# A change to a kernel

A Trainium2 kernel in Tile for eight cores. Each change is traced through the code before it is run; then its result is given, and at the end why.

## The reference

~~~python
import numpy as np
import jax
import jax.numpy as jnp
def _softmax(x, axis=-1):
    return jax.nn.softmax(x, axis=axis)
def _gelu(x):
    return jax.nn.gelu(x, approximate=True)
def _silu(x):
    return jax.nn.silu(x)
def _sigmoid(x):
    return jax.nn.sigmoid(x)
def _layernorm(x, axis=-1, eps=1e-5):
    m = jnp.mean(x, axis=axis, keepdims=True)
    v = jnp.var(x, axis=axis, keepdims=True)
    return (x - m) / jnp.sqrt(v + eps)
def _scatter_add(tgt, idx, src, axis=0):
    return tgt.at[idx].add(src)
def _segment_sum(src, seg, n):
    return jax.ops.segment_sum(src, seg, n)
kernel_name = 'mk_conv_seq_d1_conv_nchw256_4bc06a'
def setup_float32(seed: int = 0):
    np.random.seed(seed)
    _w = jnp.asarray
    def _rec_inputs():
        import jax
        import jax.numpy as jnp
        _gk = jax.random.key(0)
        x = 7.22e-05 + 1 * jax.random.normal(jax.random.fold_in(_gk, 1), (32, 256, 32, 32), jnp.float32)
        return x
    x = _rec_inputs()
    def _L0_conv_setup():
        import jax, jax.numpy as jnp
        import numpy as np
        T_FRAME = 8
        BN_EPS = 1e-05
        def _conv1x1(x_flat, w, b):
            return jnp.einsum('oc,ncp->nop', w, x_flat) + b[None, :, None]
        key = jax.random.key(0)
        ks = jax.random.split(key, 9)
        N, C, H, W = (32, 256, 32, 32)
        scale = 1.0 / np.sqrt(C)
        return {'x': jax.random.normal(ks[0], (N, C, H, W), dtype=jnp.float32), 'w1': jax.random.normal(ks[1], (C, C), dtype=jnp.float32) * scale, 'b1': jax.random.normal(ks[2], (C,), dtype=jnp.float32) * 0.01, 'w2': jax.random.normal(ks[3], (C, C), dtype=jnp.float32) * scale, 'b2': jax.random.normal(ks[4], (C,), dtype=jnp.float32) * 0.01, 'w0': jax.random.normal(ks[5], (C, C), dtype=jnp.float32) * scale, 'b0': jax.random.normal(ks[6], (C,), dtype=jnp.float32) * 0.01, 'gamma': jax.random.normal(ks[7], (C,), dtype=jnp.float32) * 0.1 + 1.0, 'beta': jax.random.normal(ks[8], (C,), dtype=jnp.float32) * 0.01}
    _L0_conv_all = _L0_conv_setup()
    _L0_conv_in = {k: v for k, v in _L0_conv_all.items() if k in ('w1', 'b1', 'w2', 'b2', 'w0', 'b0', 'gamma', 'beta', )}
    del _L0_conv_all
    return {
        "x": x,
        "L0_conv_w1": _L0_conv_in["w1"],
        "L0_conv_b1": _L0_conv_in["b1"],
        "L0_conv_w2": _L0_conv_in["w2"],
        "L0_conv_b2": _L0_conv_in["b2"],
        "L0_conv_w0": _L0_conv_in["w0"],
        "L0_conv_b0": _L0_conv_in["b0"],
        "L0_conv_gamma": _L0_conv_in["gamma"],
        "L0_conv_beta": _L0_conv_in["beta"],
    }
def reference_float32(x, L0_conv_w1, L0_conv_b1, L0_conv_w2, L0_conv_b2, L0_conv_w0, L0_conv_b0, L0_conv_gamma, L0_conv_beta):
    import jax
    import jax.numpy as jnp
    def _L0_conv_ref(x, w1, b1, w2, b2, w0, b0, gamma, beta):
        import jax, jax.numpy as jnp
        import numpy as np
        T_FRAME = 8
        BN_EPS = 1e-05
        def _conv1x1(x_flat, w, b):
            return jnp.einsum('oc,ncp->nop', w, x_flat) + b[None, :, None]
        N, C, H, W = x.shape
        T = T_FRAME
        V = N // T
        xv = x.reshape(V, T, C, H, W)
        x1 = jnp.concatenate([xv[:, :1], xv[:, :-1]], axis=1)
        x2 = jnp.concatenate([x1[:, :1], x1[:, :-1]], axis=1)
        HW = H * W
        xf = x.reshape(N, C, HW)
        x1f = x1.reshape(N, C, HW)
        x2f = x2.reshape(N, C, HW)
        phi1 = _conv1x1(x1f, w1, b1)
        phi2 = _conv1x1(x2f, w2, b2)
        phi0 = _conv1x1(xf, w0, b0)
        scores = jnp.einsum('nca,ncb->nab', phi1, phi2) * C ** (-0.5)
        attn = jax.nn.softmax(scores, axis=2)
        out = jnp.einsum('ntg,ncg->nct', attn, phi0)
        out = out.reshape(N, C, H, W)
        mean = jnp.mean(out, axis=(0, 2, 3), keepdims=True)
        var = jnp.var(out, axis=(0, 2, 3), keepdims=True)
        out = (out - mean) * jax.lax.rsqrt(var + BN_EPS)
        out = out * gamma[None, :, None, None] + beta[None, :, None, None]
        return x + out
    def _gn(v, G=32, eps=1e-5):
        B_, C_, H_, W_ = v.shape
        g = v.reshape(B_, G, C_ // G, H_, W_)
        m = jnp.mean(g, axis=(2, 3, 4), keepdims=True)
        s = jnp.var(g, axis=(2, 3, 4), keepdims=True)
        return ((g - m) / jnp.sqrt(s + eps)).reshape(v.shape)
    def _ln_c(v, eps=1e-6):
        m = jnp.mean(v, axis=1, keepdims=True)
        s = jnp.var(v, axis=1, keepdims=True)
        return (v - m) / jnp.sqrt(s + eps)
    def _ln_t(v, eps=1e-5):
        m = jnp.mean(v, axis=-1, keepdims=True)
        s = jnp.var(v, axis=-1, keepdims=True)
        return (v - m) / jnp.sqrt(s + eps)
    def _to_tokens(v):
        B_, C_, H_, W_ = v.shape
        return v.reshape(B_, C_, H_ * W_).transpose(0, 2, 1)
    def _from_tokens(t, like):
        B_, C_, H_, W_ = like.shape
        return t.transpose(0, 2, 1).reshape(B_, C_, H_, W_)
    x = _L0_conv_ref(x, L0_conv_w1, L0_conv_b1, L0_conv_w2, L0_conv_b2, L0_conv_w0, L0_conv_b0, L0_conv_gamma, L0_conv_beta)
    return x
_drawn_inputs = setup_float32
def setup_float32(seed=0):
    import zlib
    import numpy as np
    out = dict(_drawn_inputs(seed))
    spreads = {}
    factors = {'L0_conv_b1': 8.0, 'L0_conv_b2': 8.0, 'L0_conv_b0': 8.0, 'L0_conv_beta': 8.0}
    for name, (base, spread) in spreads.items():
        noise = np.random.default_rng([zlib.crc32(name.encode()), seed]).standard_normal(out[name].shape)
        drawn = base * np.exp(spread * noise) if base else spread * noise
        out[name] = jnp.asarray(drawn.astype(out[name].dtype))
    for name, factor in factors.items():
        out[name] = (out[name] * factor).astype(out[name].dtype)
    return out
def setup_inputs():
    return {k: jnp.asarray(v).astype(jnp.bfloat16) for k, v in setup_float32(0).items()}
def reference(**inputs):
    out = reference_float32(**{k: v.astype(jnp.float32) for k, v in inputs.items()})
    return jax.tree.map(lambda v: v.astype(jnp.bfloat16), out)
~~~

## The kernel

This version passes the check below.

~~~python
import contextlib
from concourse import bass, mybir
from concourse.libnrt import PhysicalAddress, logical_to_physical_core_id
from concourse.kernels.custom_comms.operand import get_peer_info
from concourse.masks import make_identity
BF = mybir.dt.bfloat16
F32 = mybir.dt.float32
F32R = mybir.dt.float32r
ET = mybir.EngineType
ACT = mybir.ActivationFunctionType
ALU = mybir.AluOpType
AX = mybir.AxisListType
P = 128
T = 8
NTOT = 32 * 1024
EPS = 1e-5
GROUP = [list(range(8))]
def input_shard_spec():
    return {"x": (("core_a", "core_b"), None, None, None)}
def route_to_rank0(arm):
    lg0 = arm.logical - arm.logical % 8
    p0 = PhysicalAddress.from_phys(
        logical_to_physical_core_id(lg0, arm.node_id_4, trn_type="TRN2"), node_id=arm.node_id_4)
    return get_peer_info(arm.pa, p0)
def kernel(tc, ins, outs):
    nc = tc.nc
    with contextlib.ExitStack() as es:
        es.enter_context(tc.manual_schedule(engines={ET.PE, ET.Activation, ET.DVE, ET.SP}))
        body(tc, nc, ins, outs, es)
def body(tc, nc, ins, outs, es):
    out = outs[0]
    x = ins["x"]
    pid = nc.sync.partition_id()
    h = pid % 2
    xv = x.rearrange("f (c p) y z -> f p c (y z)", p=P)
    keep = es.enter_context(tc.sbuf_pool(name="keep", bufs=1))
    ps = es.enter_context(tc.psum_pool(name="ps", bufs=1))
    psx = [tc.psum_pool(name="ps0", bufs=1)]
    psx.append(psx[0].__enter__())
    def S_tile(name):
        return ps.tile([P, 2, 512], F32, name=name, tag="S", bufs=2)
    def S3_tile(name):
        return psx[1].tile([P, 2, 512], F32, name=name, tag="S3", bufs=1)
    def u_tile(name, dt=F32, n=512):
        return ps.tile([P, n], dt, name=name, tag="u", bufs=2)
    def x_tile(name, n=512):
        return psx[1].tile([P, n], F32, name=name, tag="x", bufs=2)
    w1 = keep.tile([P, 2, 256], BF, name="w1")
    w2 = keep.tile([P, 2, 256], BF, name="w2")
    w0 = keep.tile([P, 2, 256], BF, name="w0")
    xin = keep.tile([P, 2, T, 1024], BF, name="xin")
    vb = keep.tile([2, P], BF, name="vb")
    vecs = keep.tile([4, P], BF, name="vecs")
    def load_x(f):
        nc.sync.dma_start(out=xin[:, :, f, 0:512], in_=xv[f][:, :, bass.ds(h * 512, 512)])
        nc.sync.dma_start(out=xin[:, :, f, 512:1024], in_=xv[f][:, :, bass.ds(512 - h * 512, 512)])
    def row(nm):
        return ins[nm].rearrange("(o p) -> o p", p=P)
    nc.scalar.dma_start(out=w1[:], in_=ins["L0_conv_w1"].rearrange("(o p) c -> p o c", p=P))
    nc.gpsimd.dma_start(out=w2[:], in_=ins["L0_conv_w2"].rearrange("(o p) c -> p o c", p=P))
    load_x(0)
    nc.sync.dma_start(out=w0[:], in_=ins["L0_conv_w0"].rearrange("(o p) c -> p o c", p=P))
    nc.scalar.dma_start(out=vb[:], in_=row("L0_conv_b1"))
    nc.gpsimd.dma_start(out=vecs[0:2, :], in_=row("L0_conv_gamma"))
    nc.gpsimd.dma_start(out=vecs[2:4, :], in_=row("L0_conv_beta"))
    ident = keep.tile([P, P], BF, name="ident")
    make_identity(nc, ident[:])
    junk = keep.tile([P, 512], BF, name="junk")
    nc.vector.memset(junk[:], 0.0)
    warm = S3_tile("warm")
    def warm_pe(n):
        for _ in range(n):
            nc.tensor.matmul(warm[:, 0, :], lhsT=junk[:, 0:P], rhs=junk[:], start=True, stop=True)
    warm_pe(6)
    z = keep.tile([P, T, 2, 512], BF, name="z")
    stat = keep.tile([P, 4, T], F32, name="stat")
    pkt = keep.tile([P, 2, 4], F32, name="pkt")
    nmax = keep.tile([P, 28], F32, name="nmax")
    Lsum = keep.tile([P, 28], F32, name="Lsum")
    Rall = keep.tile([P, 28], F32, name="Rall")
    p1 = tc.sbuf_pool(name="p1", bufs=1)
    p1e = p1.__enter__()
    pe = tc.sbuf_pool(name="pE", bufs=4)
    pE = pe.__enter__()
    xT = p1e.tile([P, T, 8, 256], BF, name="xT")
    nhalf = keep.tile([P, 2], F32, name="nhalf")
    nc.gpsimd.memset(nhalf[:], -0.5)
    def tr_x(f):
        for c in range(2):
            nc.sync.dma_start_transpose(out=xT[:, f, :, c * P:(c + 1) * P], in_=xin[:, c, f, :])
    load_x(1)
    tr_x(0)
    load_x(2)
    tr_x(1)
    m_sb = keep.tile([P, 2, 256], BF, name="m_sb")
    r_sb = keep.tile([P, 2], F32, name="r_sb")
    w0T = keep.tile([P, 2, 256], BF, name="w0T")
    vcol = keep.tile([P, 4], F32, name="vcol")
    b1c = keep.tile([P, 2], BF, name="b1c")
    attn = [(0, 0)] + [(t - 1, t - 2) for t in range(2, T)]
    a_of = [0, 0] + list(range(1, 7))
    qs, ETs, Us = {}, {}, {}
    late = []
    def do_q(i, banks=None, on_act=False):
        f1 = attn[i][0]
        qs[i] = pE.tile([P, 2, 512], BF, name=f"q{i}", tag="q", bufs=3)
        ETs[i] = pE.tile([P, 8, 512], BF, name=f"ET{i}", tag="ET")
        if banks is None:
            banks = [x_tile(f"qp{i}_{half}")[:] for half in range(2)]
        for half in range(2):
            for kh in range(2):
                nc.tensor.matmul(banks[half], lhsT=m_sb[:, kh, half * P:(half + 1) * P], rhs=xin[:, kh, f1, 0:512],
                                 start=kh == 0, stop=kh == 1)
        if on_act:
            nc.scalar.activation(qs[i][:, 0, :], banks[0], ACT.Identity, bias=r_sb[:, 0:1])
        else:
            nc.vector.tensor_scalar(qs[i][:, 0, :], banks[0], r_sb[:, 0:1], None, ALU.add)
        nc.scalar.activation(qs[i][:, 1, :], banks[1], ACT.Identity, bias=r_sb[:, 1:2])
    def flush():
        while late:
            late.pop(0)()
    def do_S(i, tb, tile=S_tile, on_pool=False):
        f2 = attn[i][1]
        sp = tile(f"sp{i}_{tb}")
        k = i * 4 + tb
        for kh in range(2):
            for n in range(2):
                nc.tensor.matmul(sp[:, n, :], lhsT=qs[i][:, kh, tb * P:(tb + 1) * P],
                                 rhs=xin[:, kh, f2, n * 512:(n + 1) * 512], start=kh == 0, stop=kh == 1)
        nc.vector.tensor_reduce(nmax[:, k:k + 1], sp[:], AX.XY, ALU.max, negate=True)
        flush()
        E = pE.tile([P, 1024], BF, name=f"E{i}_{tb}", tag="E", bufs=8)
        nc.scalar.activation(E[:], sp[:].rearrange("p n t -> p (n t)"), ACT.Exp, bias=nmax[:, k:k + 1],
                             accum_out=Lsum[:, k:k + 1])
        def norm():
            nc.vector.reciprocal(Rall[:, k:k + 1], Lsum[:, k:k + 1])
            if on_pool:
                nc.gpsimd.tensor_scalar(E[:], E[:], Rall[:, k:k + 1], 1.0, ALU.mult, ALU.mult)
            else:
                nc.vector.tensor_scalar(E[:], E[:], Rall[:, k:k + 1], None, ALU.mult)
            nc.sync.dma_start_transpose(out=ETs[i][:, :, tb * P:(tb + 1) * P], in_=E[:])
        late.append(norm)
    ups = {}
    def do_U(f, c, part):
        if part == 0:
            ups[f, c] = u_tile(f"up{f}_{c}")
        if f not in Us:
            Us[f] = keep.tile([P, 2, 512], BF, name=f"U{f}", tag="U", bufs=2)
        up = ups[f, c]
        for j in range(4 * part, 4 * part + 4):
            nc.tensor.matmul(up[:], lhsT=xT[:, f, j, c * P:(c + 1) * P], rhs=ETs[a_of[f]][:, j, :],
                             start=j == 0, stop=j == 7)
        if part == 1:
            nc.vector.tensor_copy(Us[f][:, c, :], up[:])
    squares = []
    def do_Z(f):
        zp = [x_tile(f"zp{f}_{o}") for o in range(2)]
        for o in range(2):
            for c in range(2):
                nc.tensor.matmul(zp[o][:], lhsT=w0T[:, c, o * P:(o + 1) * P], rhs=Us[f][:, c, :],
                                 start=c == 0, stop=c == 1)
        for o in range(2):
            nc.scalar.activation(z[:, f, o, :], zp[o][:], ACT.Identity, accum_out=stat[:, o, f:f + 1])
            squares.append((f, o))
    def square():
        f, o = squares.pop(0)
        sq = keep.tile([P, 512], BF, name=f"sq{f}_{o}", tag="sq", bufs=1)
        nc.scalar.activation(sq[:], z[:, f, o, :], ACT.Square, accum_out=stat[:, 2 + o, f:f + 1])
    vp = u_tile("vp", BF, 1024)
    nc.tensor.transpose(vp[:, 0:2], vb[:], ident[0:2, 0:2])
    nc.vector.tensor_copy(b1c[:], vp[:, 0:2])
    mp = [S_tile(f"mp{mh}") for mh in range(2)]
    for mh in range(2):
        for oh in range(2):
            nc.tensor.matmul(mp[mh][:, 0, 0:256], lhsT=w1[:, oh, mh * P:(mh + 1) * P], rhs=w2[:, oh, :],
                             start=oh == 0, stop=oh == 1)
    nc.vector.tensor_scalar(m_sb[:, 0, :], mp[0][:, 0, 0:256], 1.0 / 16, None, ALU.mult)
    nc.scalar.activation(m_sb[:, 1, :], mp[1][:, 0, 0:256], ACT.Identity, scale=1.0 / 16)
    rp = u_tile("rp")
    for mh in range(2):
        for oh in range(2):
            nc.tensor.matmul(rp[:, mh:mh + 1], lhsT=w2[:, oh, mh * P:(mh + 1) * P], rhs=b1c[:, oh:oh + 1],
                             start=oh == 0, stop=oh == 1)
    nc.vector.tensor_scalar(r_sb[:], rp[:, 0:2], 1.0 / 16, None, ALU.mult)
    do_q(0, [u_tile("q0a")[:], u_tile("q0b")[:]])
    wp = S3_tile("wp")[:, 0, :].bitcast(BF)
    for c in range(2):
        for o in range(2):
            nc.tensor.transpose(wp[:, c * 256 + o * P:c * 256 + (o + 1) * P], w0[:, o, c * P:(c + 1) * P], ident[:])
    nc.tensor.transpose(wp[:, 512:516], vecs[:], ident[0:4, 0:4])
    nc.vector.tensor_copy(w0T[:], wp[:, 0:512].rearrange("p (c o) -> p c o", c=2))
    nc.vector.tensor_copy(vcol[:], wp[:, 512:516])
    do_S(0, 0, S_tile, True)
    do_S(0, 1, S_tile, True)
    do_q(1, [u_tile("q1a")[:], u_tile("q1b")[:]], on_act=True)
    do_S(0, 2, S3_tile, True)
    do_S(0, 3, S_tile)
    do_q(2, [u_tile("q2a")[:], u_tile("q2b")[:]], on_act=True)
    do_S(1, 0, S_tile, True)
    do_S(1, 1, S3_tile, True)
    load_x(3)
    do_S(1, 2, S_tile, True)
    do_S(1, 3, S_tile, True)
    tr_x(2)
    psx[0].__exit__(None, None, None)
    psx[:] = [tc.psum_pool(name="ps1", bufs=1)]
    psx.append(psx[0].__enter__())
    n = 0
    for unit in range(4 * T - 4):
        f, c, part = unit // 4, unit // 2 % 2, unit % 2
        do_U(f, c, part)
        if f > 0 and unit % 4 == 0:
            do_Z(f - 1)
        if unit % 4 == 2 and f < 4:
            do_q(f + 3)
        if n < 20 and unit >= 1.05 * n:
            do_S(2 + n // 4, n % 4)
            n += 1
        else:
            flush()
        if unit % 4 == 0 and f + 3 < T:
            tr_x(f + 3)
        if unit % 4 == 2 and f + 4 < T:
            load_x(f + 4)
        if f > 0 and unit % 4 in (1, 2):
            square()
    fl = T - 1
    Us[fl] = keep.tile([P, 2, 512], BF, name=f"U{fl}", tag="U", bufs=2)
    ul = {}
    rows = [slice(0, 384), slice(384, 512)]
    def U_part(th, c):
        t = rows[th]
        up = ul[th, c] = u_tile(f"upl{th}_{c}", n=t.stop - t.start)
        for j in range(8):
            nc.tensor.matmul(up[:], lhsT=xT[:, fl, j, c * P:(c + 1) * P], rhs=ETs[a_of[fl]][:, j, t],
                             start=j == 0, stop=j == 7)
        nc.vector.tensor_copy(Us[fl][:, c, t], up[:])
    def Z_part(th):
        t = rows[th]
        n = t.stop - t.start
        zp = [x_tile(f"zpl{th}_{o}", n=n) for o in range(2)]
        for c in range(2):
            for o in range(2):
                nc.tensor.matmul(zp[o][:], lhsT=w0T[:, c, o * P:(o + 1) * P], rhs=Us[fl][:, c, t],
                                 start=c == 0, stop=c == 1)
        acc = [stat[:, i, fl:fl + 1] if th == 0 else pkt[:, 1, i:i + 1] for i in range(4)]
        zs = [z[:, fl, o, t] for o in range(2)]
        sq = [keep.tile([P, n], BF, name=f"sql{th}_{o}", tag=f"sql{th}{o}") for o in range(2)]
        nc.scalar.activation(zs[0], zp[0][:], ACT.Identity, accum_out=acc[0])
        nc.vector.tensor_scalar(zs[1], zp[1][:], 1.0, None, ALU.mult, ALU.add, accum_out=acc[1])
        nc.scalar.activation(sq[0][:], zs[0], ACT.Square, accum_out=acc[2])
        nc.vector.scalar_tensor_tensor(sq[1][:], zs[1], 1.0, zs[1], ALU.mult, ALU.mult, accum_out=acc[3])
    U_part(0, 0)
    do_Z(fl - 1)
    U_part(0, 1)
    square()
    square()
    U_part(1, 0)
    Z_part(0)
    U_part(1, 1)
    nc.vector.tensor_reduce(pkt[:, 0, :], stat[:], AX.X, ALU.add)
    pe.__exit__(None, None, None)
    p1.__exit__(None, None, None)
    tail = es.enter_context(tc.sbuf_pool(name="tail", bufs=1))
    recv = [tail.tile([P, T, 2, 512], BF, name=f"recv{r}") for r in range(1, 8)]
    Z_part(1)
    psx[0].__exit__(None, None, None)
    gath = keep.tile([P, 16, 4], F32, name="gath")
    zpool = keep
    zout = z
    ov = out.rearrange("(v t) (h p) y x -> v t p h (y x)", v=4, h=2)
    with tc.collective(replica_groups=GROUP, shared_outs=[gath[:]] + [r[:] for r in recv], sems=T + 2) as cc:
        inc = cc.remote_dma_broadcast_einops(gath[:].rearrange("p (r a) k -> p r (a k)", a=2), pkt[:].rearrange("p a k -> p (a k)"), remote_sem=cc.sems[T + 1], repeat="R p f -> S p R f")
        cc.wait_inc(cc.sems[T + 1], inc, acquire=[gath[:]])
        sm = keep.tile([P, 16], F32, name="sm")
        st, m2, var, rstd, a, b, mg = sm[:, 0:4], *(sm[:, 4 + 2 * i:6 + 2 * i] for i in range(6))
        nc.vector.tensor_reduce(st, gath[:].rearrange("p r k -> p k r"), AX.X, ALU.add)
        nc.vector.scalar_tensor_tensor(m2, st[:, 0:2], 1.0 / (NTOT * NTOT), st[:, 0:2], ALU.mult, ALU.mult)
        nc.vector.scalar_tensor_tensor(var, st[:, 2:4], 1.0 / NTOT, m2, ALU.mult, ALU.subtract)
        nc.vector.tensor_scalar(var, var, 0.0, EPS, ALU.max, ALU.add)
        nc.gpsimd.tensor_tensor(rstd, var, nhalf[:], ALU.pow)
        nc.vector.scalar_tensor_tensor(mg, st[:, 0:2], 1.0 / NTOT, vcol[:, 0:2], ALU.mult, ALU.mult)
        nc.vector.tensor_tensor(mg, mg, rstd, ALU.mult)
        nc.vector.tensor_tensor(b, vcol[:, 2:4], mg, ALU.subtract)
        nc.vector.tensor_tensor(a, rstd, vcol[:, 0:2], ALU.mult)
        def on_dve(zt, f, o):
            nc.vector.tensor_scalar(zt[:, o, :], z[:, f, o, :], a[:, o:o + 1], b[:, o:o + 1], ALU.mult, ALU.add)
        def on_act(zt, f, o):
            nc.scalar.activation(zt[:, o, :], z[:, f, o, :], ACT.Identity, bias=b[:, o:o + 1], scale=a[:, o:o + 1])
        zts = {}
        def scale(f):
            zt = zts[f] = keep.tile([P, 2, 512], BF, name=f"zt{f}", tag="zt", bufs=4)
            on_act(zt, f, 1 if f == 0 else 0)
            if f in (1, 2, 3):
                nc.gpsimd.tensor_scalar(zt[:, 1, :], z[:, f, 1, :], a[:, 1:2], b[:, 1:2], ALU.mult, ALU.add)
            else:
                on_dve(zt, f, 0 if f == 0 else 1)
        def add(f, o=slice(0, 2)):
            nc.vector.tensor_tensor(zout[:, f, o], zts[f][:, o], xin[:, o, f, 0:512], ALU.add)
        scale(0)
        add(0, slice(0, 1))
        scale(1)
        add(0, slice(1, 2))
        for f in range(1, T):
            if f + 1 < T:
                scale(f + 1)
            add(f)
        def sem_of(r, k):
            return cc.sems[0 if r < 4 else T] if k == 0 else cc.sems[k]
        for arm in tc.SwitchCoreId([ET.Pool, ET.SP], n=256):
            r = arm.logical % 8
            if r == 0:
                cc.wait_entry_barrier(synchronizes=[])
                def store(s, k, o=slice(0, 2)):
                    src = zout if s == 0 else recv[s - 1]
                    nc.sync.dma_start(out=ov[s // 2, k][:, o, (s % 2) * 512:(s % 2) * 512 + 512], in_=src[:, k, o])
                store(0, 0, slice(0, 1))
                store(0, 0, slice(1, 2))
                for k in range(1, 5):
                    store(0, k)
                cc.wait_inc(sem_of(1, 0), 16 * 3, acquire=[y[:, 0] for y in recv[0:3]])
                for s in range(1, 4):
                    store(s, 0)
                cc.wait_inc(sem_of(4, 0), 8 * 4, acquire=[y[:, 0] for y in recv[3:]])
                for s in range(4, 8):
                    store(s, 0)
                for k in range(1, T):
                    if k == 1:
                        for own in range(5, T):
                            store(0, own)
                    cc.wait_inc(cc.sems[k], 16 * 3 + 8 * 4, acquire=[y[:, k] for y in recv])
                    for s in range(1, 8):
                        store(s, k)
            else:
                i = route_to_rank0(arm)
                for k in range(T):
                    cc.remote_dma(recv[r - 1][:, k], zout[:, k], remote_sem=sem_of(r, k), pid=i.peer_pid,
                                  routing_id=i.peer_routing_id, dma_engine_mask=i.peer_dma_mask)
~~~

## The check

Each version is built for the chip and then run in the instruction-level simulator with its race detector on. The run must end, and the outputs must be finite and agree with the reference within bounds. A version can fail by a data race, a semaphore race, a deadlock, NaN or inf, wrong values, a read of memory that it has not written, or a refusal by the build. The simulator fills memory that was never written with NaN and refuses most reads of bytes that still belong to an earlier tile. Tile gives a tile its slot at its first write; tiles of one tag take their slots in the order in which the code first writes them, while other ready work may be reordered; a deadlock over slots is found when the kernel is built.

## Change 1, to the kernel above

~~~diff
--- before.py
+++ after.py
@@ -73,8 +73,8 @@
             nc.tensor.matmul(warm[:, 0, :], lhsT=junk[:, 0:P], rhs=junk[:], start=True, stop=True)
     warm_pe(6)
     z = keep.tile([P, T, 2, 512], BF, name="z")
-    stat = keep.tile([P, 4, T], F32, name="stat")
-    pkt = keep.tile([P, 2, 4], F32, name="pkt")
+    stat = keep.tile([P, 4, T - 1], F32, name="stat")
+    pkt = keep.tile([P, 3, 4], F32, name="pkt")
     nmax = keep.tile([P, 28], F32, name="nmax")
     Lsum = keep.tile([P, 28], F32, name="Lsum")
     Rall = keep.tile([P, 28], F32, name="Rall")
@@ -83,8 +83,8 @@
     pe = tc.sbuf_pool(name="pE", bufs=4)
     pE = pe.__enter__()
     xT = p1e.tile([P, T, 8, 256], BF, name="xT")
-    nhalf = keep.tile([P, 2], F32, name="nhalf")
-    nc.gpsimd.memset(nhalf[:], -0.5)
+    ones = keep.tile([P, 1], F32, name="ones")
+    nc.gpsimd.memset(ones[:], 1.0)
     def tr_x(f):
         for c in range(2):
             nc.sync.dma_start_transpose(out=xT[:, f, :, c * P:(c + 1) * P], in_=xin[:, c, f, :])
@@ -224,6 +224,8 @@
             load_x(f + 4)
         if f > 0 and unit % 4 in (1, 2):
             square()
+    scr = keep.tile([P, 2], F32, name="scr")
+    nc.scalar.activation(scr[:, 0:1], ones[:], ACT.Sqrt)
     fl = T - 1
     Us[fl] = keep.tile([P, 2, 512], BF, name=f"U{fl}", tag="U", bufs=2)
     ul = {}
@@ -243,43 +245,47 @@
             for o in range(2):
                 nc.tensor.matmul(zp[o][:], lhsT=w0T[:, c, o * P:(o + 1) * P], rhs=Us[fl][:, c, t],
                                  start=c == 0, stop=c == 1)
-        acc = [stat[:, i, fl:fl + 1] if th == 0 else pkt[:, 1, i:i + 1] for i in range(4)]
+        acc = [pkt[:, 1 + th, i:i + 1] for i in range(4)]
         zs = [z[:, fl, o, t] for o in range(2)]
         sq = [keep.tile([P, n], BF, name=f"sql{th}_{o}", tag=f"sql{th}{o}") for o in range(2)]
         nc.scalar.activation(zs[0], zp[0][:], ACT.Identity, accum_out=acc[0])
         nc.vector.tensor_scalar(zs[1], zp[1][:], 1.0, None, ALU.mult, ALU.add, accum_out=acc[1])
         nc.scalar.activation(sq[0][:], zs[0], ACT.Square, accum_out=acc[2])
-        nc.vector.scalar_tensor_tensor(sq[1][:], zs[1], 1.0, zs[1], ALU.mult, ALU.mult, accum_out=acc[3])
+        def rest():
+            nc.vector.scalar_tensor_tensor(sq[1][:], zs[1], 1.0, zs[1], ALU.mult, ALU.mult, accum_out=acc[3])
+        return rest
     U_part(0, 0)
     do_Z(fl - 1)
-    U_part(0, 1)
     square()
     square()
+    U_part(0, 1)
     U_part(1, 0)
-    Z_part(0)
+    nc.vector.tensor_reduce(pkt[:, 0, :], stat[:], AX.X, ALU.add)
+    rest = Z_part(0)
     U_part(1, 1)
-    nc.vector.tensor_reduce(pkt[:, 0, :], stat[:], AX.X, ALU.add)
+    rest()
     pe.__exit__(None, None, None)
     p1.__exit__(None, None, None)
     tail = es.enter_context(tc.sbuf_pool(name="tail", bufs=1))
     recv = [tail.tile([P, T, 2, 512], BF, name=f"recv{r}") for r in range(1, 8)]
-    Z_part(1)
+    Z_part(1)()
     psx[0].__exit__(None, None, None)
-    gath = keep.tile([P, 16, 4], F32, name="gath")
+    gath = keep.tile([P, 24, 4], F32, name="gath")
     zpool = keep
     zout = z
     ov = out.rearrange("(v t) (h p) y x -> v t p h (y x)", v=4, h=2)
-    with tc.collective(replica_groups=GROUP, shared_outs=[gath[:]] + [r[:] for r in recv], sems=T + 2) as cc:
-        inc = cc.remote_dma_broadcast_einops(gath[:].rearrange("p (r a) k -> p r (a k)", a=2), pkt[:].rearrange("p a k -> p (a k)"), remote_sem=cc.sems[T + 1], repeat="R p f -> S p R f")
-        cc.wait_inc(cc.sems[T + 1], inc, acquire=[gath[:]])
+    with tc.collective(replica_groups=GROUP, shared_outs=[gath[:]] + [r[:] for r in recv], sems=2 * T + 1) as cc:
+        inc = cc.remote_dma_broadcast_einops(gath[:].rearrange("p (r a) k -> p r (a k)", a=3), pkt[:].rearrange("p a k -> p (a k)"), remote_sem=cc.sems[2 * T], repeat="R p f -> S p R f")
+        cc.wait_inc(cc.sems[2 * T], inc, acquire=[gath[:]])
         sm = keep.tile([P, 16], F32, name="sm")
         st, m2, var, rstd, a, b, mg = sm[:, 0:4], *(sm[:, 4 + 2 * i:6 + 2 * i] for i in range(6))
         nc.vector.tensor_reduce(st, gath[:].rearrange("p r k -> p k r"), AX.X, ALU.add)
         nc.vector.scalar_tensor_tensor(m2, st[:, 0:2], 1.0 / (NTOT * NTOT), st[:, 0:2], ALU.mult, ALU.mult)
         nc.vector.scalar_tensor_tensor(var, st[:, 2:4], 1.0 / NTOT, m2, ALU.mult, ALU.subtract)
         nc.vector.tensor_scalar(var, var, 0.0, EPS, ALU.max, ALU.add)
-        nc.gpsimd.tensor_tensor(rstd, var, nhalf[:], ALU.pow)
+        nc.scalar.activation(rstd, var, ACT.Sqrt)
         nc.vector.scalar_tensor_tensor(mg, st[:, 0:2], 1.0 / NTOT, vcol[:, 0:2], ALU.mult, ALU.mult)
+        nc.vector.reciprocal(rstd, rstd)
         nc.vector.tensor_tensor(mg, mg, rstd, ALU.mult)
         nc.vector.tensor_tensor(b, vcol[:, 2:4], mg, ALU.subtract)
         nc.vector.tensor_tensor(a, rstd, vcol[:, 0:2], ALU.mult)
@@ -291,7 +297,7 @@
         def scale(f):
             zt = zts[f] = keep.tile([P, 2, 512], BF, name=f"zt{f}", tag="zt", bufs=4)
             on_act(zt, f, 1 if f == 0 else 0)
-            if f in (1, 2, 3):
+            if f in (1, 2):
                 nc.gpsimd.tensor_scalar(zt[:, 1, :], z[:, f, 1, :], a[:, 1:2], b[:, 1:2], ALU.mult, ALU.add)
             else:
                 on_dve(zt, f, 0 if f == 0 else 1)
@@ -306,30 +312,26 @@
                 scale(f + 1)
             add(f)
         def sem_of(r, k):
-            return cc.sems[0 if r < 4 else T] if k == 0 else cc.sems[k]
+            return cc.sems[2 * k + (r >= 4)]
         for arm in tc.SwitchCoreId([ET.Pool, ET.SP], n=256):
             r = arm.logical % 8
             if r == 0:
                 cc.wait_entry_barrier(synchronizes=[])
                 def store(s, k, o=slice(0, 2)):
-                    src = zout if s == 0 else recv[s - 1]
-                    nc.sync.dma_start(out=ov[s // 2, k][:, o, (s % 2) * 512:(s % 2) * 512 + 512], in_=src[:, k, o])
+                    src = recv[s - 1][:, k] if s else zout[:, k]
+                    nc.sync.dma_start(out=ov[s // 2, k][:, o, (s % 2) * 512:(s % 2) * 512 + 512], in_=src[:, o])
                 store(0, 0, slice(0, 1))
                 store(0, 0, slice(1, 2))
-                for k in range(1, 5):
-                    store(0, k)
-                cc.wait_inc(sem_of(1, 0), 16 * 3, acquire=[y[:, 0] for y in recv[0:3]])
-                for s in range(1, 4):
-                    store(s, 0)
-                cc.wait_inc(sem_of(4, 0), 8 * 4, acquire=[y[:, 0] for y in recv[3:]])
-                for s in range(4, 8):
-                    store(s, 0)
-                for k in range(1, T):
-                    if k == 1:
-                        for own in range(5, T):
-                            store(0, own)
-                    cc.wait_inc(cc.sems[k], 16 * 3 + 8 * 4, acquire=[y[:, k] for y in recv])
-                    for s in range(1, 8):
+                for f in range(1, 6):
+                    store(0, f)
+                for k in range(T):
+                    if k in (1, 2):
+                        store(0, 5 + k)
+                    cc.wait_inc(sem_of(1, k), 16 * 3, acquire=[y[:, k] for y in recv[0:3]])
+                    for s in range(1, 4):
+                        store(s, k)
+                    cc.wait_inc(sem_of(4, k), 8 * 4, acquire=[y[:, k] for y in recv[3:]])
+                    for s in range(4, 8):
                         store(s, k)
             else:
                 i = route_to_rank0(arm)
~~~

### Trace

1. Hunks in order.
 - `stat` shrinks to [P,4,7]; `pkt` grows to [P,3,4].
 - `nhalf` becomes `ones` [P,1], set to 1.0 by Pool.
 - New `scr` and a `Sqrt` on ACT after the main loop.
 - `Z_part` writes its sums to `pkt[:, 1 + th, i]` and returns `rest`, which holds the last DVE instruction.
 - The last-frame order moves: both `square()` calls precede `U_part(0, 1)`, and the `stat` reduce precedes `Z_part(0)`.
 - `gath` becomes [P,24,4], with a=3 in the rearrange; 17 semaphores, index 16 for the gather.
 - `rstd` comes from ACT `Sqrt` plus DVE `reciprocal`.
 - `scale(3)` moves its half from Pool to DVE.
 - `sem_of` is 2k + (r >= 4); the stores of rank 0 are reordered.

2. Does every column of the smaller `stat` get written before the moved reduce, and nothing past it? `do_Z(f)` writes `stat[:, o, f:f + 1]`. The loop covers units 0..27, f = 0..6, and calls `do_Z(f - 1)` at units 4, 8, ..., 24, so f = 0..5. `square()` runs at units 5, 6, 9, 10, ..., 25, 26: 12 pops for 12 pushes. After the loop `do_Z(6)` pushes two and two `square()` calls pop them. Columns 0..6 of all four rows are then written, and the reduce stands after them in the text. Frame 7 no longer touches `stat`. The reduce is [P,4,7] to [P,4], fp32.

3. Is `pkt` full before the broadcast? Row 0 is written by the reduce. `Z_part(0)` targets row 1: ACT writes 0 and 2, DVE writes 1, and `rest()` writes 3. `Z_part(1)()` does the same for row 2, calling the closure at once. `rest` is called after `U_part(1, 1)`; its `sq`, `zs` and `acc` are locals of that call, so th = 1 cannot rebind them. Twelve of twelve words are written before `remote_dma_broadcast_einops` reads `pkt`.

4. Can the new last-frame order form a cycle over slots? PE, ACT and DVE keep written order under `manual_schedule`.
 - PE: upl0_0, zp6, upl0_1, upl1_0, zpl0, upl1_1, zpl1.
 - DVE: copies of upl0_0, upl0_1, upl1_0, the reduce, `tensor_scalar` on zpl0_1, copy of upl1_1, `rest`, then the th = 1 pair.
 - ACT: `Sqrt` on `ones`, z6 twice, two squares, then zpl0_0 and its square, and so on.

 Tag "u" has two slots: upl0_0 takes the slot of up6_0, whose copy was at unit 25, and upl0_1 that of up6_1, copied at unit 27. upl1_0 needs the copy of upl0_0, the first DVE item. upl1_1 needs the copy of upl0_1, the second.

 Tag "x": zpl0 needs zp6 read by ACT, which waits only for PE's earlier zp6. zpl1 needs zpl0 read by ACT and by `tensor_scalar` on DVE; the latter waits behind the reduce, which waits for ACT squares of z6. ACT reaches those without zpl0. Us[7] takes the slot of Us[5], last read by `do_Z(5)` at unit 24. Every edge points backwards in the text, so no ring forms.

5. Does the early pool exit still follow the last reader? `U_part(1, 1)` is the last to read `xT` and `ETs`, and it stands before `pe.__exit__`. The delayed `rest` uses only `keep` tiles. A peer sends into `recv` only after its coefficients, which need rank 0's `pkt`; rows 1 and 2 of that packet come after the U matmuls of rank 0. The overlay of `recv` is ordered as far as the printed lines go; the inside of the collective is not printed.

6. Are the new ACT operations legal and fed? `ones` is written in full by `nc.gpsimd.memset(ones[:], 1.0)`. `scr[:, 0:1]` is written and never read. For the real one, `var` is max(var, 0) + EPS, so above zero, fp32 in SBUF. The slices of `sm` are st 0:4, m2 4:6, var 6:8, rstd 8:10, a 10:12, b 12:14, mg 14:16, disjoint. `reciprocal(rstd, rstd)` on DVE comes before both reads of `rstd`, in `mg` and in `a`. This is 1/sqrt(var + EPS), what the power -0.5 gave. The Trainium skill, ScalarE: Activation LUTs, gives sqrt at most 58 ULP measured over [1,2) and advises a measurement where precision matters; an error of that order is far under bf16 rounding. The same page says that an activation missing from the active set yields garbage, but that a compiler pass puts a load before each one that needs it. No use of `nhalf` is left.

7. Do the gather shapes agree? `gath` rearranged with r = 8, a = 3 is [P,8,12]; `pkt` flattens to [P,12], repeated by R. The reduce over "p k r" sums 24 rows per k: 8 cores times (frames 0..6, rows 0:384, rows 384:512). Each z element is counted once, and NTOT = 32768 still fits. The wait uses the returned `inc` on sems[16], which `sem_of` never gives (its largest is 2*7 + 1 = 15).

8. Do the semaphore counts match? In the old code sems[0] counted 16*3 from r = 1..3 and sems[T] counted 8*4 from r = 4..7, and for k >= 1 one semaphore got the sum 80. So 16 per send from r < 4 and 8 from r >= 4 were already the sizes. Now for k = 0: sem 0 gets 48, sem 1 gets 32; k = 3: sems 6 and 7; k = 7: sems 14 and 15. The waits are exactly 48 and 32, the full totals, so no partial set can meet them. `acquire` lists recv[0:3], ranks 1..3, before stores s = 1..3, and recv[3:], ranks 4..7, before s = 4..7. Each (s, k) is acquired before its store. Seventeen is small against the 256 semaphores on the core, of which some are reserved. A limit inside `tc.collective` is not printed.

9. Are the stores of rank 0's own part complete? k = 0 in two halves, f = 1..5 from the range, 6 at k = 1 and 7 at k = 2: eight frames, once each. `src[:, o]` on a [P,2,512] slice gives [P,2,512] or [P,1,512], equal to the destination's `[:, o, 512 wide]`. `store(0, 5)` now stands before the first receive wait; its source is written by this core's DVE, and peers need nothing from it.

10. Does moving frame 3 to DVE break `zt`? With f = 3, `on_act` writes half 0 and `on_dve(zt, 3, 1)` half 1, so both are written before `add(3)`. Tag "zt" has four slots; zt4 needs `add(0)`, which DVE issues before `scale(4)`. Nothing stalls. Space grows by a few hundred bytes at most (`pkt`, `gath`, `scr`), with `keep` near 71 KiB and `recv` 112 KiB, well under 208 KiB.

11. No fault was found. The riskiest new access is the broadcast read of `pkt[:, 1, 3]`, whose write was deferred; the line `rest()` before the pool exits closes it. What remains open is how the collective takes 17 semaphores and a 48-byte packet. The forecast is a pass.

Verdict before the run: it passes the check (chance of passing: 89 in 100).

### Result

The version passed the check.

## Why change 1 passed

A near version gave wrong values:

~~~text
AssertionError: relative error 2.967672e+00 > 2e-2
assert 2.9676723377643106 < 0.02
~~~

From that version to this one:

~~~diff
--- before.py
+++ after.py
@@ -255,13 +255,11 @@
             nc.vector.scalar_tensor_tensor(sq[1][:], zs[1], 1.0, zs[1], ALU.mult, ALU.mult, accum_out=acc[3])
         return rest
+    U_part(0, 0)
     do_Z(fl - 1)
-    U_part(0, 0)
-    for f, o in squares:
-        sq = keep.tile([P, 512], BF, name=f"sqd{f}_{o}", tag="sqd", bufs=1)
-        nc.vector.scalar_tensor_tensor(sq[:], z[:, f, o, :], 1.0, z[:, f, o, :], ALU.mult, ALU.mult,
-                                       accum_out=stat[:, 2 + o, f:f + 1])
+    square()
+    square()
     U_part(0, 1)
+    U_part(1, 0)
     nc.vector.tensor_reduce(pkt[:, 0, :], stat[:], AX.X, ALU.add)
-    U_part(1, 0)
     rest = Z_part(0)
     U_part(1, 1)
@@ -300,5 +298,8 @@
             zt = zts[f] = keep.tile([P, 2, 512], BF, name=f"zt{f}", tag="zt", bufs=4)
             on_act(zt, f, 1 if f == 0 else 0)
-            on_dve(zt, f, 0 if f == 0 else 1)
+            if f in (1, 2):
+                nc.gpsimd.tensor_scalar(zt[:, 1, :], z[:, f, 1, :], a[:, 1:2], b[:, 1:2], ALU.mult, ALU.add)
+            else:
+                on_dve(zt, f, 0 if f == 0 else 1)
         def add(f, o=slice(0, 2)):
             nc.vector.tensor_tensor(zout[:, f, o], zts[f][:, o], xin[:, o, f, 0:512], ALU.add)
@@ -313,5 +314,4 @@
         def sem_of(r, k):
             return cc.sems[2 * k + (r >= 4)]
-        extra = {f: keep.tile([P, 2, 512], BF, name=f"extra{f}") for f in (6, 7)}
         for arm in tc.SwitchCoreId([ET.Pool, ET.SP], n=256):
             r = arm.logical % 8
@@ -319,18 +319,13 @@
                 cc.wait_entry_barrier(synchronizes=[])
                 def store(s, k, o=slice(0, 2)):
-                    src = recv[s - 1][:, k] if s else extra[k] if k in extra else zout[:, k]
+                    src = recv[s - 1][:, k] if s else zout[:, k]
                     nc.sync.dma_start(out=ov[s // 2, k][:, o, (s % 2) * 512:(s % 2) * 512 + 512], in_=src[:, o])
-                for f in (7, 6):
-                    for o in range(2):
-                        nc.gpsimd.tensor_scalar(extra[f][:, o, :], z[:, f, o, :], a[:, o:o + 1], b[:, o:o + 1],
-                                                ALU.mult, ALU.add)
-                    nc.gpsimd.tensor_tensor(extra[f][:], extra[f][:], xin[:, :, f, 0:512], ALU.add)
                 store(0, 0, slice(0, 1))
                 store(0, 0, slice(1, 2))
-                for f in (1, 7, 2, 3, 6, 4):
+                for f in range(1, 6):
                     store(0, f)
                 for k in range(T):
-                    if k == 1:
-                        store(0, 5)
+                    if k in (1, 2):
+                        store(0, 5 + k)
                     cc.wait_inc(sem_of(1, k), 16 * 3, acquire=[y[:, k] for y in recv[0:3]])
                     for s in range(1, 4):
~~~

The place most easily broken is the in-place output: `zout = z`. `add(f)` does `tensor_tensor(zout[:, f, o], zts[f][:, o], ...)`, so after it the raw convolution result of frame f is gone from `z`. That holds here because each frame's only late readers of raw `z` are the `scale(f)` instructions, which stand before `add(f)`, and because rank 0 stores what `add` left: `src = recv[s - 1][:, k] if s else zout[:, k]`.

The near version stored frames 6 and 7 from `extra`. Inside rank 0's arm, after the loop that ran `add(f)` for f = 1..7, Pool computed `extra[f]` from `z[:, f, o, :]` with `a` and `b`, then added `xin`. The program order gives a*(a*z + b + x) + b + x instead of a*z + b + x. Tile orders such a read after the write, so no race was reported, only finite wrong numbers: relative error 2.967672e+00 against 2e-2. The message does not name the place; these lines are certain to be wrong. They spoil 2 of rank 0's 8 frames, 1/32 of the whole output.

The deciding rule comes from the code: `zout` and `z` are one tile.

On a chip. No chip run of this version is shown, and a pass in the simulator leaves that open.

The trace in hindsight. The forecast was right. Steps 9 and 10 came nearest: step 9 counted rank 0's eight own frames, which the code stores from `zout`, and step 10 put both halves of `zt` before `add(3)`. Neither asked whether raw `z` is read after `add` overwrites it, which is the point the near version breaks; step 11 ranked the `pkt` read first instead.

Recounted: 12 squares in the main loop, 24 gathered rows, semaphore indices 0 to 15 plus 16, totals 48 and 32, a 48-byte packet per partition, eight own frames in nine stores (frame 0 in two halves), 112 KiB of `recv`.

Step 5 rests on the unprinted inside of the collective for the overlay of `recv`. The pass settles, for the simulator, the doubt over 17 semaphores and the packet, and that overlay.

To carry over. When a kernel writes its output over the tile that holds the raw input (`zout = z`), check in any change that adds or moves a reader of the raw tile that it stands before the overwriting instruction of the same frame. Tile keeps the order written for conflicting accesses to one tile, so a late read is not a race, only a wrong value.
